# Row-maximum path of the attention phase: half-height causal-mask matmuls, head order of the block maxima, and the high/low split of the negated maxima moved after their transpose

A Trainium2 kernel in raw Bass, reviewed for correctness before it was run.

## The reference

~~~python
import numpy as np
import jax
import jax.numpy as jnp
def _softmax(x, axis=-1):
    return jax.nn.softmax(x, axis=axis)
def _gelu(x):
    return jax.nn.gelu(x, approximate=True)
def _silu(x):
    return jax.nn.silu(x)
def _sigmoid(x):
    return jax.nn.sigmoid(x)
def _layernorm(x, axis=-1, eps=1e-05):
    m = jnp.mean(x, axis=axis, keepdims=True)
    v = jnp.var(x, axis=axis, keepdims=True)
    return (x - m) / jnp.sqrt(v + eps)
def _scatter_add(tgt, idx, src, axis=0):
    return tgt.at[idx].add(src)
def _segment_sum(src, seg, n):
    return jax.ops.segment_sum(src, seg, n)
kernel_name = 'mk_seq_postln_d1_jaxref_r8_c61703'
def setup_inputs(seed: int=0):
    np.random.seed(seed)
    _w = jnp.asarray
    def _L0_attn_setup():
        import jax, jax.numpy as jnp
        import numpy as np
        D_MODEL = 256
        N_HEADS = 16
        HEAD_DIM = D_MODEL // N_HEADS
        ROPE_THETA = 10000.0
        BATCH = 2
        SEQ_LEN = 256
        def _apply_rope(x):
            S = x.shape[2]
            inv_freq = 1.0 / ROPE_THETA ** (jnp.arange(0, HEAD_DIM, 2, dtype=jnp.float32) / HEAD_DIM)
            t = jnp.arange(S, dtype=jnp.float32)
            freqs = jnp.outer(t, inv_freq)
            cos = jnp.cos(freqs)
            sin = jnp.sin(freqs)
            x1 = x[..., 0::2]
            x2 = x[..., 1::2]
            rot = jnp.stack([x1 * cos - x2 * sin, x1 * sin + x2 * cos], axis=-1)
            return rot.reshape(x.shape)
        key = jax.random.key(seed)
        ks = jax.random.split(key, 5)
        scale = 1.0 / np.sqrt(D_MODEL)
        x = jax.random.normal(ks[0], (BATCH, SEQ_LEN, D_MODEL), dtype=jnp.float32)
        Wq = jax.random.normal(ks[1], (D_MODEL, D_MODEL), dtype=jnp.float32) * scale
        Wk = jax.random.normal(ks[2], (D_MODEL, D_MODEL), dtype=jnp.float32) * scale
        Wv = jax.random.normal(ks[3], (D_MODEL, D_MODEL), dtype=jnp.float32) * scale
        Wo = jax.random.normal(ks[4], (D_MODEL, D_MODEL), dtype=jnp.float32) * scale
        return {'x': x, 'Wq': Wq, 'Wk': Wk, 'Wv': Wv, 'Wo': Wo}
    _L0_attn_in = _L0_attn_setup()
    def _L0_ffn_setup():
        import jax, jax.numpy as jnp
        import numpy as np
        def _sparsify_2to4(h):
            B, S, I = h.shape
            g = h.reshape(B, S, I // 4, 4)
            a = jnp.abs(g)
            _, idx = jax.lax.top_k(a, 2)
            pos = jnp.arange(4)
            mask = (pos == idx[..., 0:1]) | (pos == idx[..., 1:2])
            return (g * mask.astype(g.dtype)).reshape(B, S, I)
        key = jax.random.key(seed)
        k1, k2, k3, k4 = jax.random.split(key, 4)
        B, S, H, I = (4, 256, 256, 1024)
        x = jax.random.normal(k1, (B, S, H), dtype=jnp.float32)
        w_gate = jax.random.normal(k2, (H, I), dtype=jnp.float32) / np.sqrt(H)
        w_up = jax.random.normal(k3, (H, I), dtype=jnp.float32) / np.sqrt(H)
        w_down = jax.random.normal(k4, (I, H), dtype=jnp.float32) / np.sqrt(I)
        return {'x': x, 'w_gate': w_gate, 'w_up': w_up, 'w_down': w_down}
    _L0_ffn_in = _L0_ffn_setup()
    _d = {'L0_attn_x': _L0_attn_in['x'], 'L0_attn_Wq': _L0_attn_in['Wq'], 'L0_attn_Wk': _L0_attn_in['Wk'], 'L0_attn_Wv': _L0_attn_in['Wv'], 'L0_attn_Wo': _L0_attn_in['Wo'], 'L0_ffn_w_gate': _L0_ffn_in['w_gate'], 'L0_ffn_w_up': _L0_ffn_in['w_up'], 'L0_ffn_w_down': _L0_ffn_in['w_down']}
    _x0 = _d['L0_attn_x']
    _d['L0_attn_x'] = jax.random.normal(jax.random.fold_in(jax.random.key(seed), 1), (8, 512, 256), dtype=_x0.dtype)
    del _x0
    return _d
def reference(L0_attn_x, L0_attn_Wq, L0_attn_Wk, L0_attn_Wv, L0_attn_Wo, L0_ffn_w_gate, L0_ffn_w_up, L0_ffn_w_down):
    def _L0_attn_ref(x, Wq, Wk, Wv, Wo):
        import jax, jax.numpy as jnp
        import numpy as np
        D_MODEL = 256
        N_HEADS = 16
        HEAD_DIM = D_MODEL // N_HEADS
        ROPE_THETA = 10000.0
        BATCH = 2
        SEQ_LEN = 256
        def _apply_rope(x):
            S = x.shape[2]
            inv_freq = 1.0 / ROPE_THETA ** (jnp.arange(0, HEAD_DIM, 2, dtype=jnp.float32) / HEAD_DIM)
            t = jnp.arange(S, dtype=jnp.float32)
            freqs = jnp.outer(t, inv_freq)
            cos = jnp.cos(freqs)
            sin = jnp.sin(freqs)
            x1 = x[..., 0::2]
            x2 = x[..., 1::2]
            rot = jnp.stack([x1 * cos - x2 * sin, x1 * sin + x2 * cos], axis=-1)
            return rot.reshape(x.shape)
        B, S, _ = x.shape
        q = (x @ Wq.T).reshape(B, S, N_HEADS, HEAD_DIM).transpose(0, 2, 1, 3)
        k = (x @ Wk.T).reshape(B, S, N_HEADS, HEAD_DIM).transpose(0, 2, 1, 3)
        v = (x @ Wv.T).reshape(B, S, N_HEADS, HEAD_DIM).transpose(0, 2, 1, 3)
        q = _apply_rope(q)
        k = _apply_rope(k)
        scores = jnp.einsum('bhqd,bhkd->bhqk', q, k) / np.sqrt(HEAD_DIM).astype(np.float32)
        causal = jnp.tril(jnp.ones((S, S), dtype=bool))
        scores = jnp.where(causal, scores, -jnp.inf)
        attn = jax.nn.softmax(scores, axis=-1)
        out = jnp.einsum('bhqk,bhkd->bhqd', attn, v)
        out = out.transpose(0, 2, 1, 3).reshape(B, S, N_HEADS * HEAD_DIM)
        return out @ Wo.T
    def _L0_ffn_ref(x, w_gate, w_up, w_down):
        import jax, jax.numpy as jnp
        import numpy as np
        def _sparsify_2to4(h):
            B, S, I = h.shape
            g = h.reshape(B, S, I // 4, 4)
            a = jnp.abs(g)
            _, idx = jax.lax.top_k(a, 2)
            pos = jnp.arange(4)
            mask = (pos == idx[..., 0:1]) | (pos == idx[..., 1:2])
            return (g * mask.astype(g.dtype)).reshape(B, S, I)
        h = jax.nn.silu(jnp.einsum('bsh,hi->bsi', x, w_gate)) * jnp.einsum('bsh,hi->bsi', x, w_up)
        h_sparse = _sparsify_2to4(h)
        return jnp.einsum('bsi,ih->bsh', h_sparse, w_down)
    x = L0_attn_x
    x = _layernorm(x + _L0_attn_ref(x, L0_attn_Wq, L0_attn_Wk, L0_attn_Wv, L0_attn_Wo), axis=-1)
    x = _layernorm(x + _L0_ffn_ref(x, L0_ffn_w_gate, L0_ffn_w_up, L0_ffn_w_down), axis=-1)
    return x
_drawn_inputs = setup_inputs
def setup_inputs(seed=0):
    import zlib
    import numpy as np
    out = dict(_drawn_inputs(seed))
    spreads = {}
    factors = {}
    for name, (base, spread) in spreads.items():
        noise = np.random.default_rng([zlib.crc32(name.encode()), seed]).standard_normal(out[name].shape)
        drawn = base * np.exp(spread * noise) if base else spread * noise
        out[name] = jnp.asarray(drawn.astype(out[name].dtype))
    for name, factor in factors.items():
        out[name] = (out[name] * factor).astype(out[name].dtype)
    return out
~~~

## The kernel before

This version passed the check below.

Parts that the change does not touch are left out, as marked.

~~~python
from contextlib import ExitStack
import concourse.bass as bass
from concourse import mybir
f32 = mybir.dt.float32
f32r = mybir.dt.float32r
bf16 = mybir.dt.bfloat16
ALU = mybir.AluOpType
ACT = mybir.ActivationFunctionType
AX = mybir.AxisListType
P = 128
B, S, D = 8, 512, 256
H, DH = 16, 16
I = 1024
NT = S // P
NC = D // P
HH = H // 2
EPS = 1e-5
NEG = -1e30
G4 = 4
NG = H // G4
ROWS = 64
ROWS_MAX = 3 * DH
ROWS_EXP = 3 * DH + 2
SLOTS = 20
STEPS = 20
FILLS = 20
Q3, Q02, Q1 = range(3)
FILL_KIND = [(0, Q3), (0, Q02), (1, Q3), (1, Q02), (0, Q1)]
FILL_AT = -25
WTILE = [0, 2, 1, 3]
WIN = 3
FIRST = {Q3: 9, Q02: 2, Q1: 6}
MISC = [
# ... lines 34 to 37 left out
BANK = {(op, i): n % 3 for n, (op, i, _) in enumerate(MISC)}
T_PART = [0, 2, 1, 3]
V_FIRST, V_LAST = 0, 3
PV_FIRST_AT, PV_REST_AT = 3, 6
ROPE_AT = [-49, -49, -48, -47, -47, -46, -45, -45, -44, -44, -43, -43]
SPLIT_AT = [-54, -53]
QUARTER_AT = [-32, -30, -25, -20]
# ... lines 45 to 49 left out
LN_AT = [47, 48]
G_FROM, G_TO = -50, SLOTS * (B - 1) + 51
WARM_FROM, WARM, WARM_END = SLOTS * (B - 1), 2, 24
def slot_of(op, b, i):
# ... lines 54 to 60 left out
    return SLOTS * b + at
def batch_at(g, at):
    b, r = divmod(g - at, SLOTS)
    return b if r == 0 and 0 <= b < B else None
def batches_of(g, op, i, later=0):
    return [b for b in range(B) if slot_of(op, b, i) + later == g]
def misc_at(g):
# ... lines 68 to 76 left out
USES = bank_uses()
# ... lines 78 to 81 left out
class Shared:
    def __init__(self, nc, ctx):
        def sb(name, shape, dt=f32):
            return ctx.enter_context(nc.sbuf_tensor(name, shape, dt))
        def stack(pair):
            flat = pair[:].rearrange("p l c k q -> p (l c k q)")
            return flat.rearrange("p (hh n) -> p hh n", n=S)
# ... lines 89 to 94 left out
        self.x1_out = ctx.enter_context(nc.semaphore("x1_out"))
# ... lines 96 to 98 left out
        self.weights_in = ctx.enter_context(nc.semaphore("ffn_weights_in"))
        self.xr_in = ctx.enter_context(nc.semaphore("xr_in"))
        self.w_parts = ctx.enter_context(nc.semaphore("w_parts"))
# ... lines 102 to 109 left out
def attention_phase(nc, x, xT, wqkvT, woT, cos, sin, ffn_weights, q_parts, k_parts, x1, shared):
    ctx = ExitStack()
    with ctx:
        def sb(name, shape, dt=f32):
            return ctx.enter_context(nc.sbuf_tensor(name, shape, dt))
        def sem(name):
            return ctx.enter_context(nc.semaphore(name))
        wqkv_h = sb("wqkv_h", [P, NC, 3 * D], f32r)
        wqkv_l = sb("wqkv_l", [P, NC, 3 * D], f32r)
        wo_h = sb("wo_h", [P, NC, D], f32r)
        wo_l = sb("wo_l", [P, NC, D], f32r)
        cos_sb = sb("cos_sb", [P, NT, 2, DH])
        sin_sb = sb("sin_sb", [P, NT, 2, DH])
        ident = shared.ident
        ident_b = sb("ident_b", [P, P], bf16)
        mask_b = sb("mask_b", [P, 2, P], bf16)
        mhalf = sb("mhalf", [P, NT])
        ones = sb("ones", [2, S])
        xT_sb = shared.xT_sb
        xh = [shared.xh0, sb("xh1", [P, NC, S], f32r)]
        xl = [sb(f"xl{i}", [P, NC, S], f32r) for i in range(2)]
        qk_raw = shared.qk_raw
        rope_s = sb("rope_s", [P, 2 * D])
        qk_rot = shared.qk_rot
        part_h = sb("part_h", [P, 4, S], f32r)
        part_l = sb("part_l", [P, 4, S], f32r)
        q_st = [shared.q_st0, sb("q_st1", [P, HH, S], f32r)[:]]
        k_st = [shared.k_st0, sb("k_st1", [P, HH, S], f32r)[:]]
        v_sb = [shared.v_sb0, sb("v_sb1", [P, NT, H, 32])]
        bmax = sb("bmax", [P, H, NT * WIN])
        nmax = sb("nmax", [P, H, NT])
        nmax_h = sb("nmax_h", [P, H, NT], f32r)
        nmax2 = sb("nmax2", [P, NT, 2 * H])
        nmaxT = sb("nmaxT", [2 * H, S], f32r)
        prob0 = sb("prob0", [P, G4, S])
        prob13 = sb("prob13", [P, G4, S])
        prob2 = sb("prob2", [P, G4, 2 * P])
        oT_sb = [sb(f"oT_sb{i}", [P, NG, S]) for i in range(2)]
        rden = sb("rden", [P, NT, H, 1])
        attn = sb("attn", [P, NT, D])
        aT_h = sb("aT_h", [P, NC, S], f32r)
        aT_l = sb("aT_l", [P, NC, S], f32r)
        y_sb = shared.y_sb
# ... lines 153 to 157 left out
        mx_ps = ctx.enter_context(nc.psum_tensor("mx_ps", [P, 2, S], f32))
        ex_ps = ctx.enter_context(nc.psum_tensor("ex_ps", [P, 2, S], f32))
        pv_ps = ctx.enter_context(nc.psum_tensor("pv_ps", [P, S], f32))
        mi_ps = [ctx.enter_context(nc.psum_tensor(f"mi_ps{i}", [P, S], f32)) for i in range(3)]
# ... lines 162 to 173 left out
        mi_full = [sem(f"mi_full{i}") for i in range(3)]
        mi_ev = [sem(f"mi_ev{i}") for i in range(3)]
        rope = sem("rope")
        qkT_h = sem("qkT_h")
        spill = [sem(f"spill{i}") for i in range(2)]
        stack = [[sem(f"stack{par}{j}") for j in range(NG)] for par in range(2)]
        mx_done = sem("mx_done")
        mx_read = sem("mx_read")
        nm = sem("nm")
        nm_dma = sem("nm_dma")
        ex_done = sem("ex_done")
        ex_act = sem("ex_act")
        masked = sem("masked")
        pv_done = sem("pv_done")
        oT_ev = sem("oT_ev")
        rden_s = sem("rden_s")
        aT_hs = sem("aT_hs")
        stat = sem("stat")
        mv = sem("mv")
# ... lines 193 to 195 left out
        PER_SPILL, PER_STACK, PER_NM = 4 * 16, 8 * 16, 4 * 16
        PV_PER, MASKS, LN_PER = 2 * NG, 4 * NG, 4
        def bank_of(op, i):
            return mi_ps[BANK[op, i]]
        def wait_made(engine, op, b, i):
            engine.wait_ge(mi_full[BANK[op, i]], USES[op, b, i])
        def wait_evacuated(engine, op, b, i):
            engine.wait_ge(mi_ev[BANK[op, i]], USES[op, b, i])
        def fill_banks(b, f):
            return ex_ps if b == 0 and f % 2 else mx_ps
        raw_qk = prob0[:, 0:NC, :]
# ... lines 207 to 233 left out
        def _(sp):
# ... lines 235 to 239 left out
            for dst, src in ((cos_sb, cos), (sin_sb, sin)):
                sp.dma_start(dst[:], src.rearrange("(t p) a d -> p t a d", p=P)).then_inc(w_in, 16)
            sp.wait_ge(ones_s, 1)
            for par in range(2):
                for hp in range(2):
                    lo = ROWS * hp + ROWS_MAX
                    sp.dma_start(k_st[par][lo:lo + 2].bitcast(f32),
                                 ones[:, None, :].broadcast_to([2, HH, S])).then_inc(ones_in, 16)
            def load_xT(b):
                sp.wait_ge(x_split, 2 * b)
# ... lines 250 to 261 left out
            def fill_stack(b, j):
# ... lines 263 to 266 left out
                for dst, parts, places in ((q_st[b % 2], q_parts[b % 2], ((0, 0, 2 * DH), (2 * DH, DH, DH))),
                                           (k_st[b % 2], k_parts[b % 2], ((0, 0, DH), (DH, 0, 2 * DH)))):
                    for hp in range(2):
                        src = parts.rearrange("(hh hp) r n -> hp r hh n", hp=2)[hp]
                        for to, at, n in places:
                            lo = ROWS * hp + to
                            sp.dma_start(dst[lo:lo + n, hh].bitcast(f32), src[at:at + n, hh]).then_inc(stack[b % 2][j], 16)
            def place_maxima(b):
                wait_evacuated(sp, "nm", b, 0)
                if b >= 2:
                    sp.wait_ge(ex_done, STEPS * (b - 1))
                for hp in range(2):
                    for e in range(2):
                        row, at = HH * (2 * hp + e), ROWS * hp + ROWS_MAX + e
                        sp.dma_start(q_st[b % 2][at:at + 1].bitcast(f32),
                                     nmaxT[row:row + HH].bitcast(f32)).then_inc(nm_dma, 16)
            def load_x(b):
                if b > 0:
                    sp.wait_ge(x1_out, 16 * b)
                sp.dma_start(y_sb[:], x[b].rearrange("(t p) d -> p t d", p=P)).then_inc(x_in, 16)
            def store_x1(b):
                sp.wait_ge(ln, NT * (b + 1))
                sp.dma_start(x1[b].rearrange("(t p) d -> p t d", p=P), y_sb[:]).then_inc(x1_out, 16)
            def load_ffn_weights():
                sp.wait_ge(pv_done, PV_PER * (B - 1))
                for dst, src in zip(shared.raw_weights(), ffn_weights):
                    sp.dma_start(dst, src).then_inc(shared.weights_in, 16)
                sp.wait_ge(x1_out, 16)
                sp.dma_start(shared.xr(), x1[0].rearrange("(t p) d -> p t d", p=P)).then_inc(shared.xr_in, 16)
# ... lines 296 to 313 left out
                if (b := batch_at(g, 49)) is not None:
                    store_x1(b)
                if g == SLOTS * (B - 1) + 2:
                    load_ffn_weights()
        @block.gpsimd
        def _(pool):
            nc.gpsimd.memset(ident[:], 0.0).then_inc(const_s, 1)
            nc.gpsimd.memset(mask_b[:], 0.0).then_inc(const_s, 1)
            nc.gpsimd.memset(mhalf[:], -0.5).then_inc(const_s, 1)
            pool.wait_ge(const_s, 3)
            nc.gpsimd.affine_select(out=ident[:], in_=ident[:], compare_op=ALU.not_equal, fill=1.0, base=0,
                                    pattern=[[-1, P]], channel_multiplier=1).then_inc(const_s, 1)
            nc.gpsimd.affine_select(out=mask_b[:], in_=mask_b[:], compare_op=ALU.is_ge, fill=NEG, base=0,
                                    pattern=[[0, 2], [-1, P]], channel_multiplier=1).then_inc(const_s, 1)
            pool.wait_ge(const_s, 5)
            nc.gpsimd.tensor_copy(ident_b[:], ident[:]).then_inc(idb_s, 1)
            for i in range(2):
                nc.gpsimd.memset(v_sb[i][:], 1.0).then_inc(v_ones, 1)
            def split_high(b):
                pool.wait_ge(xT_in, 16 * (b + 1))
                if b >= 2:
                    wait_made(pool, "V", b - 2, V_LAST)
                nc.gpsimd.tensor_scalar(xh[b % 2][:], xT_sb[:], 1.0, None, ALU.mult).then_inc(x_split, 1)
            def split_low(b):
                pool.wait_ge(x_split, 2 * b + 1)
                nc.gpsimd.tensor_tensor(xl[b % 2][:], xT_sb[:], xh[b % 2][:].bitcast(f32),
                                        ALU.subtract).then_inc(x_split, 1)
            def keep_causal(block, n):
                nc.gpsimd.affine_select(out=block, in_=block, compare_op=ALU.is_ge, fill=0.0, base=0,
                                        pattern=[[0, n], [1, P]], channel_multiplier=-1).then_inc(masked, 1)
            def mask(b, n):
                s = n % 5
                if s in (1, 3, 4):
                    pool.wait_ge(ex_act, STEPS * b + n + 1)
                if s == 1:
                    keep_causal(prob0[:, :, 0:P], G4)
# ... lines 350 to 354 left out
            def layer_norm(b):
                pool.wait_ge(mv, NT * (b + 1))
                if b > 0:
                    pool.wait_ge(ln, NT * b)
                nc.gpsimd.tensor_scalar(vare[:], meanvar[:, :, 1], EPS, None, ALU.add).then_inc(rs, 1)
                pool.wait_ge(rs, LN_PER * b + 1)
                nc.gpsimd.tensor_tensor(rstd[:], vare[:], mhalf[:], ALU.pow).then_inc(rs, 1)
                pool.wait_ge(rs, LN_PER * b + 2)
                nc.gpsimd.tensor_tensor(mrstd[:], meanvar[:, :, 0], rstd[:], ALU.mult).then_inc(rs, 1)
                pool.wait_ge(rs, LN_PER * b + 3)
                nc.gpsimd.tensor_scalar(mrstd[:], mrstd[:], -1.0, None, ALU.mult).then_inc(rs, 1)
            split_high(1)
            split_low(1)
# ... lines 368 to 380 left out
        def _(act):
            act.wait_ge(xT_in, 16)
            nc.scalar.activation(xh[0][:], xT_sb[:], ACT.Copy).then_inc(x_split, 1)
            act.wait_ge(w_in, 5 * 16)
            nc.scalar.activation(wqkv_h[:, :, 0:S], raw_qk, ACT.Copy).then_inc(w_high, 1)
            nc.scalar.activation(wqkv_h[:, :, S:], raw_v, ACT.Copy).then_inc(w_high, 1)
            nc.scalar.activation(wo_h[:], raw_o, ACT.Copy).then_inc(w_high, 1)
            def ev_qk(b, t):
                wait_made(act, "QK", b, t)
                if NT * b + t >= 2:
                    act.wait_ge(rope, 3 * (NT * b + t - 2) + 2)
                nc.scalar.activation(qk_raw[:, t % 2, :], bank_of("QK", t)[:], ACT.Copy).then_inc(
                    mi_ev[BANK["QK", t]], 1)
            def ev_v(b, t):
# ... lines 395 to 399 left out
                nc.scalar.activation(v_sb[b % 2][:, t, :, 0:DH],
                                     bank_of("V", t)[:, 0:D].rearrange("p (h d) -> p h d", h=H),
                                     ACT.Copy).then_inc(mi_ev[BANK["V", t]], 1)
            def high_qkT(b, i):
                wait_made(act, "T", b, i)
                if b > 0 and i % 2 == 0:
                    act.wait_ge(spill[i // 2], PER_SPILL * b)
                nc.scalar.activation(part_h[:, i, :], bank_of("T", i)[:], ACT.Copy).then_inc(qkT_h, 1)
            def ev_nm(b):
                wait_made(act, "nm", b, 0)
                if b > 0:
                    act.wait_ge(nm_dma, PER_NM * b)
                nc.scalar.activation(nmaxT[:], bank_of("nm", 0)[0:2 * H, :], ACT.Copy).then_inc(
                    mi_ev[BANK["nm", 0]], 1)
            def high_aT(b, c):
                wait_made(act, "aT", b, c)
                if b > 0:
                    wait_made(act, "Wo", b - 1, 1)
                nc.scalar.activation(aT_h[:, c, :], bank_of("aT", c)[:], ACT.Copy).then_inc(aT_hs, 1)
            def exp_step(b, n):
                j, s = divmod(n, 5)
                act.wait_ge(ex_done, STEPS * b + n + 1)
                before = PV_PER * b + 2 * j
                if before:
                    act.wait_ge(pv_done, before - 1 if s < 2 else before)
                out = (prob0[:, 0:2, :], prob0[:, 2:4, :], prob13[:, 0:2, :], prob13[:, 2:4, :],
                       prob2[:].rearrange("p (hp r) n -> p hp (r n)", hp=2))[s]
                nc.scalar.activation(out, ex_ps[:], ACT.Exp).then_inc(ex_act, 1)
            def ev_oT(b, j):
                act.wait_ge(pv_done, PV_PER * b + 2 * j + 2)
                if j == 0 and b > 1:
                    for t in range(NT):
                        wait_made(act, "O", b - 2, t)
                nc.scalar.activation(oT_sb[b % 2][:, j, :], pv_ps[:], ACT.Copy).then_inc(oT_ev, 1)
            def apply_norm(b, u):
                act.wait_ge(rs, LN_PER * (b + 1))
# ... lines 436 to 451 left out
                        high_aT(b, i)
                for j in range(NG):
                    if (b := batch_at(g, 5 * j + PV_REST_AT)) is not None:
                        ev_oT(b, j)
                for u in range(2):
                    if (b := batch_at(g, LN_AT[u])) is not None:
                        apply_norm(b, u)
        @block.vector
        def _(dve):
            nc.vector.memset(ones[:], 1.0).then_inc(ones_s, 1)
            nc.vector.memset(bmax[:], NEG).then_inc(bmax_set, 1)
            dve.wait_ge(x_split, 1)
            nc.vector.tensor_tensor(xl[0][:], xT_sb[:], xh[0][:].bitcast(f32), ALU.subtract).then_inc(x_split, 1)
            dve.wait_ge(w_high, 1)
            nc.vector.tensor_tensor(wqkv_l[:, :, 0:S], raw_qk, wqkv_h[:, :, 0:S].bitcast(f32),
                                    ALU.subtract).then_inc(w_low, 1)
            dve.wait_ge(w_high, 2)
            nc.vector.tensor_tensor(wqkv_l[:, :, S:], raw_v, wqkv_h[:, :, S:].bitcast(f32),
                                    ALU.subtract).then_inc(w_low, 1)
            dve.wait_ge(w_high, 3)
            nc.vector.tensor_tensor(wo_l[:], raw_o, wo_h[:].bitcast(f32), ALU.subtract).then_inc(w_low, 1)
            def block_max(b, f):
                j, (pair, kind) = f // 5, FILL_KIND[f % 5]
                dve.wait_ge(mx_done, FILLS * b + f + 1)
                if b == 0 and f == 0:
                    dve.wait_ge(bmax_set, 1)
                at = FIRST[kind]
                if kind == Q1:
                    out = bmax[:, 4 * j:4 * j + 4, at:at + 2].rearrange("p (r hp) n -> p hp r n", hp=2)
                    src = fill_banks(b, f)[:].rearrange("p hp (r n k) -> p hp r n k", r=2, n=2)
                else:
                    n = {Q3: 1, Q02: 4}[kind]
                    head = 4 * j + 2 * pair
                    out = bmax[:, head:head + 2, at:at + n]
                    src = fill_banks(b, f)[:].rearrange("p hp (n k) -> p hp n k", n=n)
                nc.vector.tensor_reduce(out=out, in_=src, axis=AX.X, op=ALU.max).then_inc(mx_read, 1)
            def negate_max(b):
                dve.wait_ge(mx_read, FILLS * (b + 1))
                nc.vector.tensor_reduce(out=nmax[:], in_=bmax[:].rearrange("p h (w s) -> p h w s", w=NT),
                                        axis=AX.X, op=ALU.max, negate=True).then_inc(nm, 1)
                dve.wait_ge(nm, 4 * b + 1)
                nc.vector.tensor_copy(nmax_h[:], nmax[:]).then_inc(nm, 1)
                dve.wait_ge(nm, 4 * b + 2)
                if b > 0:
                    wait_made(dve, "nm", b - 1, 0)
                view = nmax2[:].rearrange("p w (hp e hh) -> p e hp hh w", hp=2, e=2)
                src = [a.rearrange("p (hh hp) w -> p hp hh w", hp=2) for a in (nmax[:], nmax_h[:].bitcast(f32))]
                nc.vector.tensor_copy(view[:, 0], src[1]).then_inc(nm, 1)
                nc.vector.tensor_tensor(view[:, 1], src[0], src[1], ALU.subtract).then_inc(nm, 1)
            def low_qkT(b, i):
                dve.wait_ge(qkT_h, NT * b + i + 1)
                if b > 0 and i % 2 == 0:
                    dve.wait_ge(spill[i // 2], PER_SPILL * b)
                nc.vector.tensor_tensor(part_l[:, i, :], bank_of("T", i)[:], part_h[:, i, :].bitcast(f32),
                                        ALU.subtract).then_inc(mi_ev[BANK["T", i]], 1)
            def normalise(b, t):
                o = bank_of("O", t)[:].rearrange("p (h c) -> p h c", h=H)
                wait_made(dve, "O", b, t)
# ... lines 510 to 516 left out
            def low_aT(b, c):
                dve.wait_ge(aT_hs, NC * b + c + 1)
                nc.vector.tensor_tensor(aT_l[:, c, :], bank_of("aT", c)[:], aT_h[:, c, :].bitcast(f32),
                                        ALU.subtract).then_inc(mi_ev[BANK["aT", c]], 1)
            def residual(b, u):
                wait_made(dve, "Wo", b, u)
                dve.wait_ge(x_in, 16 * (b + 1))
                y = y_sb[:, 2 * u:2 * u + 2, :]
                nc.vector.tensor_tensor(y, bank_of("Wo", u)[:].rearrange("p (t d) -> p t d", t=2), y,
                                        ALU.add).then_inc(mi_ev[BANK["Wo", u]], 1)
            def statistics(b, u):
                wait_evacuated(dve, "Wo", b, u)
# ... lines 529 to 544 left out
            def split_ffn_weight(n):
# ... lines 546 to 550 left out
                dve.wait_ge(shared.w_parts, 2 * n + 1)
                nc.vector.tensor_tensor(low, raw, high.bitcast(f32), ALU.subtract).then_inc(shared.w_parts, 1)
            for g in range(G_FROM, G_TO):
                b, f = divmod(g - FILL_AT, SLOTS)
# ... lines 555 to 557 left out
                    negate_max(b)
                for t in range(NT):
                    for b in batches_of(g, "QK", t):
                        if b < 2:
                            for k in range(3):
                                rope_op(dve, nc.vector, b, 3 * t + k)
                for i in range(4):
                    for b in batches_of(g, "T", i, later=1):
                        low_qkT(b, i)
                for t in range(NT):
                    for b in batches_of(g, "O", t, later=1):
                        normalise(b, t)
                for c in range(NC):
                    for b in batches_of(g, "aT", c, later=1):
                        low_aT(b, c)
                for u in range(2):
                    for b in batches_of(g, "Wo", u, later=1):
                        residual(b, u)
                        statistics(b, u)
# ... lines 577 to 581 left out
        def _(pe):
            def start_bank(op, b, i):
                before = USES[op, b, i] - 1
                if before:
                    pe.wait_ge(mi_ev[BANK[op, i]], before)
                return bank_of(op, i)
            def three_terms(out, lh, ll, rh, rl):
# ... lines 589 to 610 left out
            def transpose_qk(b, i):
                out, n = start_bank("T", b, i), T_PART[i]
                if i == 0:
                    pe.wait_ge(rope, 3 * NT * (b + 1))
                for t in range(NT):
                    last = nc.tensor.transpose(out[:, P * t:P * t + P], qk_rot[:, t, P * n:P * n + P], ident[:])
                last.then_inc(mi_full[BANK["T", i]], 1)
            def transpose_maxima(b):
                out = start_bank("nm", b, 0)
                pe.wait_ge(nm, 4 * (b + 1))
                for w, t in enumerate(WTILE):
                    last = nc.tensor.transpose(out[0:2 * H, P * t:P * t + P], nmax2[:, w, :], ident[:])
                last.then_inc(mi_full[BANK["nm", 0]], 1)
            def output_heads(b, t):
                out = start_bank("O", b, t)
                if t == 0:
                    pe.wait_ge(oT_ev, NG * (b + 1))
                for j in range(NG):
                    last = nc.tensor.transpose(out[:, P * j:P * j + P], oT_sb[b % 2][:, j, P * t:P * t + P], ident[:])
                last.then_inc(mi_full[BANK["O", t]], 1)
            def output_transposes(b, c):
                out = start_bank("aT", b, c)
# ... lines 633 to 635 left out
                for t in range(NT):
                    last = nc.tensor.transpose(out[:, P * t:P * t + P], attn[:, t, P * c:P * c + P], ident[:])
                last.then_inc(mi_full[BANK["aT", c]], 1)
            def output_product(b, u):
                out = start_bank("Wo", b, u)
# ... lines 641 to 645 left out
                for v in range(2):
                    tok = slice(P * (2 * u + v), P * (2 * u + v) + P)
                    last = three_terms(out[:, D * v:D * v + D], lambda c: aT_h[:, c, tok], lambda c: aT_l[:, c, tok],
                                       lambda c: wo_h[:, c, :], lambda c: wo_l[:, c, :])
                last.then_inc(mi_full[BANK["Wo", u]], 1)
            def max_masks(b, f):
                kind = FILL_KIND[f % 5][1]
                before = FILLS * b + f - (1 if b == 0 else 0)
                if before > 0:
                    pe.wait_ge(mx_read, before)
                first, step = {Q3: (3, 1), Q02: (0, 3), Q1: (1, 2)}[kind]
                for hp in range(2):
                    diagonals = fill_banks(b, f)[:, hp, :].rearrange("p (n k) -> p n k", n=NT)[:, first:NT:step, :]
                    nc.tensor.matmul(diagonals, ident_b[:], mask_b[:, 0:1 if kind == Q3 else 2, :], start=True,
                                     stop=False, skip_group_check=True)
            def max_scores(b, f):
                j, (pair, kind) = f // 5, FILL_KIND[f % 5]
                hh, par = 2 * j + pair, b % 2
                if f % 5 == 0:
                    pe.wait_ge(stack[b % 2][f // 5], PER_STACK * (b // 2 + 1))
                def scores(at, hh, qt):
                    for hp in range(2):
                        rows = slice(ROWS * hp, ROWS * hp + ROWS_MAX)
                        last = nc.tensor.matmul(fill_banks(b, f)[:, hp, at:at + (qt + 1) * P],
# ... lines 670 to 682 left out
            def score_step(b, n):
# ... lines 684 to 687 left out
                if n == 0:
                    pe.wait_ge(nm_dma, PER_NM * (b + 1))
                    pe.wait_ge(ones_in, 4 * 16)
                def scores(at, hh, kt):
                    for hp in range(2):
                        rows = slice(ROWS * hp, ROWS * hp + ROWS_EXP)
# ... lines 694 to 719 left out
            def pv_rest(b, j):
                pe.wait_ge(masked, MASKS * b + 4 * j + 4)
                pv_product(b, j, 1, lambda g: prob13[:, g, 0:3 * P])
                pv_product(b, j, 3, lambda g: prob13[:, g, 3 * P:])
                pv_product(b, j, 2, lambda g: prob2[:, 2 * (g % 2) + g // 2, :]).then_inc(pv_done, 1)
            def stay_warm(n):
                pe.wait_ge(mx_read, FILLS * B)
                for _ in range(n):
                    nc.tensor.matmul(mx_ps[:, 0, :], wqkv_h[:, 0, 0:P], wqkv_h[:, 0, 0:S], start=True, stop=True)
            pe.wait_ge(idb_s, 1)
            for g in range(G_FROM, G_TO):
                b, f = divmod(g - FILL_AT, SLOTS)
                if 0 <= b < B:
                    max_scores(b, f)
                if 0 <= g < SLOTS * B:
                    score_step(g // SLOTS, g % SLOTS)
                for j in range(NG):
                    if (b := batch_at(g, 5 * j + PV_FIRST_AT)) is not None:
                        pv_first(b, j)
# ... lines 739 to 761 left out
NK = I // P
HALVES = NK // 4
CMP = 10
HIGHS = 2 * HALVES
LN_STEPS = 4
DOWN_AFTER = {5: (0,), 6: (1,), 7: (2, 3)}
XT_AFTER = {1: 0, 5: 1}
def ffn_phase(nc, x1, out, shared):
    ctx = ExitStack()
    with ctx:
        def sb(name, shape, dt=f32):
            return ctx.enter_context(nc.sbuf_tensor(name, shape, dt))
        def sem(name):
            return ctx.enter_context(nc.semaphore(name))
        def ps(name, shape):
            return ctx.enter_context(nc.psum_tensor(name, shape, f32))
# ... lines 778 to 834 left out
        def _(sp):
# ... lines 836 to 838 left out
            def load_y(b, par):
                sp.dma_start(y_sb[par], x1[b].rearrange("(t p) d -> p t d", p=P)).then_inc(y_in, 16)
            def iteration(b, par, X=True, Dn=True):
                if Dn and not (isinstance(b, int) and b == B - 1):
                    sp.wait_ge(y_in, 16 * (b + 1))
# ... lines 844 to 861 left out
        @block.gpsimd
        def _(pool):
            nc.gpsimd.memset(mhalf[:], -0.5).then_inc(const_s, 1)
            pool.wait_ge(const_s, 1)
            def low_hm(b, par):
                pool.wait_ge(hm_hs, HIGHS * b + 2)
                nc.gpsimd.tensor_tensor(hm_l[par][:, 0:4, :], h[0][:], hm_h[par][:, 0:4, :].bitcast(f32),
                                        ALU.subtract).then_inc(hm_ls[0], 1)
            def layer_norm(b, par):
                wait_apart(pool, spare_pool, mv, NT * (b + 1))
                nc.gpsimd.tensor_scalar(vare[:], meanvar[par][:, :, 1], EPS, None, ALU.add).then_inc(rs, 1)
                pool.wait_ge(rs, LN_STEPS * b + 1)
                nc.gpsimd.tensor_tensor(rstd[par][:], vare[:], mhalf[:], ALU.pow).then_inc(rs, 1)
                pool.wait_ge(rs, LN_STEPS * b + 2)
                nc.gpsimd.tensor_tensor(mrstd[par][:], meanvar[par][:, :, 0], rstd[par][:], ALU.mult).then_inc(rs, 1)
                wait_apart(pool, spare_pool, rs, LN_STEPS * b + 3)
                nc.gpsimd.tensor_scalar(mrstd[par][:], mrstd[par][:], -1.0, None, ALU.mult).then_inc(rs, 1)
            low_hm(0, 0)
            with pool.Fori(0, 3) as i:
# ... lines 881 to 888 left out
        def _(act):
            raw = shared.raw_weights()
            def high_down(a):
                nc.scalar.activation(wd_h[:, 4 * a:4 * a + 4, :].rearrange("p k d -> p (k d)"), raw[2 + a],
                                     ACT.Copy).then_inc(w_high, 1)
            def high_x(b, c, par):
                act.wait_ge(xt_done, NC * b + c + 1)
                nc.scalar.activation(xh[par][:, c, :], x_bank(b, c), ACT.Copy).then_inc(xt_h, 1)
            def silu(b, k):
                act.wait_ge(g_done, NK * b + k + 1)
# ... lines 899 to 906 left out
            def high_hm(b, a, par):
                for r in range(2):
                    act.wait_ge(cmp_s, CMP * (HALVES * b + a) + 9 + r)
                    nc.scalar.activation(hm_h[par][:, 4 * a + 2 * r:4 * a + 2 * r + 2, :], h[a][:, 2 * r:2 * r + 2, :],
                                         ACT.Copy).then_inc(hm_hs, 1)
            def apply_norm(b, par):
                act.wait_ge(rs, LN_STEPS * (b + 1))
                for t in range(NT):
                    nc.scalar.activation(y_sb[par][:, t, :], y_sb[par][:, t, :], ACT.Identity, bias=mrstd[par][:, t:t + 1],
                                         scale=rstd[par][:, t:t + 1]).then_inc(ln, 1)
            def iteration(b, par, G=True, X=True, Dn=True, norm=True):
                if G:
                    for k in range(NK):
# ... lines 920 to 949 left out
        def _(dve):
            raw = shared.raw_weights()
            def low_down(a):
                dve.wait_ge(w_high, 1 + a)
                nc.vector.tensor_tensor(wd_l[:, 4 * a:4 * a + 4, :].rearrange("p k d -> p (k d)"), raw[2 + a],
                                        wd_h[:, 4 * a:4 * a + 4, :].rearrange("p k d -> p (k d)").bitcast(f32),
                                        ALU.subtract).then_inc(w_low, 1)
            def low_x(b, c, par):
                dve.wait_ge(xt_h, NC * b + c + 1)
                nc.vector.tensor_tensor(xl[par][:, c, :], x_bank(b, c), xh[par][:, c, :].bitcast(f32),
                                        ALU.subtract).then_inc(xt_l, 1)
            def product(b, k):
                dve.wait_ge(silu_s, NK * b + k + 1)
# ... lines 963 to 967 left out
            def compare(b, a, q):
                base = CMP * (HALVES * b + a)
                m = mag[:].rearrange("p (r e) n -> p r e n", r=2)
                if q == 0:
                    dve.wait_ge(mag_s, HALVES * b + a + 1)
                    if not (isinstance(b, int) and b == 0 and a == 0):
                        dve.wait_ge(cmp_s, base)
                    nc.vector.tensor_tensor(ext[:, 1:3, :], m[:, :, 0], m[:, :, 1], ALU.max).then_inc(cmp_s, 1)
                    nc.vector.tensor_tensor(ext[:, 0:4:3, :], m[:, :, 0], m[:, :, 1], ALU.min).then_inc(cmp_s, 1)
                elif q == 1:
                    nc.vector.tensor_tensor(win[:, :, 0], m[:, :, 0], m[:, :, 1], ALU.is_ge).then_inc(cmp_s, 1)
                    dve.wait_ge(cmp_s, base + 3)
                    nc.vector.tensor_scalar(win[:, :, 1], win[:, :, 0], -1.0, 1.0, ALU.mult,
                                            ALU.add).then_inc(cmp_s, 1)
                    nc.vector.tensor_tensor(lim[:, 0:2, :], ext[:, 0:2, :], ext[:, 2:4, :],
                                            ALU.is_ge).then_inc(cmp_s, 1)
                    dve.wait_ge(cmp_s, base + 5)
                    nc.vector.tensor_scalar(lim[:, 2:4, :], lim[:, 0:2, :], -1.0, 1.0, ALU.mult,
                                            ALU.add).then_inc(cmp_s, 1)
                elif q == 2:
                    dve.wait_ge(cmp_s, base + 6)
                    nc.vector.tensor_tensor(win[:], win[:], lim[:, 1:3, None, :].broadcast_to([P, 2, 2, S]),
                                            ALU.min).then_inc(cmp_s, 1)
                    dve.wait_ge(cmp_s, base + 7)
                    nc.vector.tensor_tensor(win[:], win[:], lim[:, 0:4:3, None, :].broadcast_to([P, 2, 2, S]),
                                            ALU.max).then_inc(cmp_s, 1)
                else:
                    dve.wait_ge(cmp_s, base + 8)
                    for r in range(2):
                        nc.vector.tensor_tensor(h[a][:, 2 * r:2 * r + 2, :], h[a][:, 2 * r:2 * r + 2, :],
                                                win[:, r], ALU.mult).then_inc(cmp_s, 1)
            def low_hm(b, par):
                for r in range(2):
                    k = 4 + 2 * r
                    dve.wait_ge(hm_hs, HIGHS * b + 3 + r)
                    nc.vector.tensor_tensor(hm_l[par][:, k:k + 2, :], h[1][:, 2 * r:2 * r + 2, :],
                                            hm_h[par][:, k:k + 2, :].bitcast(f32), ALU.subtract).then_inc(hm_ls[1], 1)
            def residual(b, t, par):
                dve.wait_ge(d_done, NT * b + t + 1)
# ... lines 1007 to 1131 left out
def build(nc, x, xT, wqkvT, woT, wg, wu, wd, cos, sin, out):
    q_parts = nc.dram_tensor("q_parts", (2, H, 2 * DH, S), f32, kind="Internal").ap()
    k_parts = nc.dram_tensor("k_parts", (2, H, 2 * DH, S), f32, kind="Internal").ap()
    x1 = nc.dram_tensor("x1", (B, S, D), f32, kind="Internal").ap()
# ... lines 1136 to 1142 left out
def kernel(**inputs):
# ... lines 1144 to 1163 left out
    args = [nc.dram_tensor(n, v.shape, mybir.dt.from_np(v.dtype), kind="ExternalInput").ap()
            for n, v in arrays.items()]
    out = nc.dram_tensor("out", (B, S, D), f32, kind="ExternalOutput").ap()
# ... lines 1167 to 1170 left out
~~~

## The change

The change shortens the work around the softmax row maximum. The causal mask goes in through 64-row matmuls that use the same row tile and bank as the score products. `bmax` is kept in (half, head) order so that `nmax` can be transposed directly. The high/low split then happens on the transposed `[16, 512]` result: ScalarE writes `nmaxT_h` and VectorE writes `nmaxT_l`. This removes three VectorE operations and several buffers, and `ones` borrows the rows of `nmaxT_l` before their first real use.

~~~diff
--- before.py
+++ after.py
@@ -120,12 +120,11 @@
         wo_l = sb("wo_l", [P, NC, D], f32r)
         cos_sb = sb("cos_sb", [P, NT, 2, DH])
         sin_sb = sb("sin_sb", [P, NT, 2, DH])
         ident = shared.ident
-        ident_b = sb("ident_b", [P, P], bf16)
+        half_id = sb("half_id", [P, 2, P], bf16)
         mask_b = sb("mask_b", [P, 2, P], bf16)
         mhalf = sb("mhalf", [P, NT])
-        ones = sb("ones", [2, S])
         xT_sb = shared.xT_sb
         xh = [shared.xh0, sb("xh1", [P, NC, S], f32r)]
         xl = [sb(f"xl{i}", [P, NC, S], f32r) for i in range(2)]
         qk_raw = shared.qk_raw
@@ -135,13 +134,13 @@
         part_l = sb("part_l", [P, 4, S], f32r)
         q_st = [shared.q_st0, sb("q_st1", [P, HH, S], f32r)[:]]
         k_st = [shared.k_st0, sb("k_st1", [P, HH, S], f32r)[:]]
         v_sb = [shared.v_sb0, sb("v_sb1", [P, NT, H, 32])]
-        bmax = sb("bmax", [P, H, NT * WIN])
+        bmax = sb("bmax", [P, 2, HH, NT * WIN])
         nmax = sb("nmax", [P, H, NT])
-        nmax_h = sb("nmax_h", [P, H, NT], f32r)
-        nmax2 = sb("nmax2", [P, NT, 2 * H])
-        nmaxT = sb("nmaxT", [2 * H, S], f32r)
+        nmaxT_h = sb("nmaxT_h", [H, S], f32r)
+        nmaxT_l = sb("nmaxT_l", [H, S], f32r)
+        ones = nmaxT_l[0:2].bitcast(f32)
         prob0 = sb("prob0", [P, G4, S])
         prob13 = sb("prob13", [P, G4, S])
         prob2 = sb("prob2", [P, G4, 2 * P])
         oT_sb = [sb(f"oT_sb{i}", [P, NG, S]) for i in range(2)]
@@ -179,8 +178,9 @@
         stack = [[sem(f"stack{par}{j}") for j in range(NG)] for par in range(2)]
         mx_done = sem("mx_done")
         mx_read = sem("mx_read")
         nm = sem("nm")
+        nm_h = sem("nm_h")
         nm_dma = sem("nm_dma")
         ex_done = sem("ex_done")
         ex_act = sem("ex_act")
         masked = sem("masked")
@@ -276,11 +276,11 @@
                 if b >= 2:
                     sp.wait_ge(ex_done, STEPS * (b - 1))
                 for hp in range(2):
                     for e in range(2):
-                        row, at = HH * (2 * hp + e), ROWS * hp + ROWS_MAX + e
+                        at, maxima = ROWS * hp + ROWS_MAX + e, (nmaxT_h, nmaxT_l)[e]
                         sp.dma_start(q_st[b % 2][at:at + 1].bitcast(f32),
-                                     nmaxT[row:row + HH].bitcast(f32)).then_inc(nm_dma, 16)
+                                     maxima[HH * hp:HH * hp + HH].bitcast(f32)).then_inc(nm_dma, 16)
             def load_x(b):
                 if b > 0:
                     sp.wait_ge(x1_out, 16 * b)
                 sp.dma_start(y_sb[:], x[b].rearrange("(t p) d -> p t d", p=P)).then_inc(x_in, 16)
@@ -319,15 +319,22 @@
         def _(pool):
             nc.gpsimd.memset(ident[:], 0.0).then_inc(const_s, 1)
             nc.gpsimd.memset(mask_b[:], 0.0).then_inc(const_s, 1)
             nc.gpsimd.memset(mhalf[:], -0.5).then_inc(const_s, 1)
-            pool.wait_ge(const_s, 3)
+            nc.gpsimd.memset(half_id[:], 0.0).then_inc(const_s, 1)
+            pool.wait_ge(const_s, 4)
             nc.gpsimd.affine_select(out=ident[:], in_=ident[:], compare_op=ALU.not_equal, fill=1.0, base=0,
                                     pattern=[[-1, P]], channel_multiplier=1).then_inc(const_s, 1)
-            nc.gpsimd.affine_select(out=mask_b[:], in_=mask_b[:], compare_op=ALU.is_ge, fill=NEG, base=0,
-                                    pattern=[[0, 2], [-1, P]], channel_multiplier=1).then_inc(const_s, 1)
-            pool.wait_ge(const_s, 5)
-            nc.gpsimd.tensor_copy(ident_b[:], ident[:]).then_inc(idb_s, 1)
+            for hp in range(2):
+                rows = slice(ROWS * hp, ROWS * hp + ROWS)
+                pool.wait_ge(const_s, 5)
+                if hp:
+                    pool.wait_ge(idb_s, 2)
+                nc.gpsimd.affine_select(out=mask_b[rows], in_=mask_b[rows], compare_op=ALU.is_ge, fill=NEG, base=0,
+                                        pattern=[[0, 2], [-1, P]], channel_multiplier=1).then_inc(idb_s, 1)
+                nc.gpsimd.affine_select(out=half_id[rows], in_=half_id[rows], compare_op=ALU.not_equal, fill=1.0,
+                                        base=0, pattern=[[ROWS, 2], [-1, P]], channel_multiplier=1).then_inc(idb_s, 1)
+            pool.wait_ge(idb_s, 4)
             for i in range(2):
                 nc.gpsimd.memset(v_sb[i][:], 1.0).then_inc(v_ones, 1)
             def split_high(b):
                 pool.wait_ge(xT_in, 16 * (b + 1))
@@ -408,10 +415,9 @@
             def ev_nm(b):
                 wait_made(act, "nm", b, 0)
                 if b > 0:
                     act.wait_ge(nm_dma, PER_NM * b)
-                nc.scalar.activation(nmaxT[:], bank_of("nm", 0)[0:2 * H, :], ACT.Copy).then_inc(
-                    mi_ev[BANK["nm", 0]], 1)
+                nc.scalar.activation(nmaxT_h[:], bank_of("nm", 0)[0:H, :], ACT.Copy).then_inc(nm_h, 1)
             def high_aT(b, c):
                 wait_made(act, "aT", b, c)
                 if b > 0:
                     wait_made(act, "Wo", b - 1, 1)
@@ -457,9 +463,9 @@
                     if (b := batch_at(g, LN_AT[u])) is not None:
                         apply_norm(b, u)
         @block.vector
         def _(dve):
-            nc.vector.memset(ones[:], 1.0).then_inc(ones_s, 1)
+            nc.vector.memset(ones, 1.0).then_inc(ones_s, 1)
             nc.vector.memset(bmax[:], NEG).then_inc(bmax_set, 1)
             dve.wait_ge(x_split, 1)
             nc.vector.tensor_tensor(xl[0][:], xT_sb[:], xh[0][:].bitcast(f32), ALU.subtract).then_inc(x_split, 1)
             dve.wait_ge(w_high, 1)
@@ -476,29 +482,29 @@
                 if b == 0 and f == 0:
                     dve.wait_ge(bmax_set, 1)
                 at = FIRST[kind]
                 if kind == Q1:
-                    out = bmax[:, 4 * j:4 * j + 4, at:at + 2].rearrange("p (r hp) n -> p hp r n", hp=2)
+                    out = bmax[:, :, 2 * j:2 * j + 2, at:at + 2]
                     src = fill_banks(b, f)[:].rearrange("p hp (r n k) -> p hp r n k", r=2, n=2)
                 else:
                     n = {Q3: 1, Q02: 4}[kind]
-                    head = 4 * j + 2 * pair
-                    out = bmax[:, head:head + 2, at:at + n]
+                    out = bmax[:, :, 2 * j + pair, at:at + n]
                     src = fill_banks(b, f)[:].rearrange("p hp (n k) -> p hp n k", n=n)
                 nc.vector.tensor_reduce(out=out, in_=src, axis=AX.X, op=ALU.max).then_inc(mx_read, 1)
             def negate_max(b):
                 dve.wait_ge(mx_read, FILLS * (b + 1))
-                nc.vector.tensor_reduce(out=nmax[:], in_=bmax[:].rearrange("p h (w s) -> p h w s", w=NT),
-                                        axis=AX.X, op=ALU.max, negate=True).then_inc(nm, 1)
-                dve.wait_ge(nm, 4 * b + 1)
-                nc.vector.tensor_copy(nmax_h[:], nmax[:]).then_inc(nm, 1)
-                dve.wait_ge(nm, 4 * b + 2)
                 if b > 0:
                     wait_made(dve, "nm", b - 1, 0)
-                view = nmax2[:].rearrange("p w (hp e hh) -> p e hp hh w", hp=2, e=2)
-                src = [a.rearrange("p (hh hp) w -> p hp hh w", hp=2) for a in (nmax[:], nmax_h[:].bitcast(f32))]
-                nc.vector.tensor_copy(view[:, 0], src[1]).then_inc(nm, 1)
-                nc.vector.tensor_tensor(view[:, 1], src[0], src[1], ALU.subtract).then_inc(nm, 1)
+                nc.vector.tensor_reduce(out=nmax[:], in_=bmax[:].rearrange("p hp hh (w s) -> p (hp hh) w s", w=NT),
+                                        axis=AX.X, op=ALU.max, negate=True).then_inc(nm, 1)
+            def low_nm(b):
+                dve.wait_ge(nm_h, b + 1)
+                if b > 0:
+                    dve.wait_ge(nm_dma, PER_NM * b)
+                else:
+                    dve.wait_ge(ones_in, 4 * 16)
+                nc.vector.tensor_tensor(nmaxT_l[:], bank_of("nm", 0)[0:H, :], nmaxT_h[:].bitcast(f32),
+                                        ALU.subtract).then_inc(mi_ev[BANK["nm", 0]], 1)
             def low_qkT(b, i):
                 dve.wait_ge(qkT_h, NT * b + i + 1)
                 if b > 0 and i % 2 == 0:
                     dve.wait_ge(spill[i // 2], PER_SPILL * b)
@@ -563,8 +569,10 @@
                                 rope_op(dve, nc.vector, b, 3 * t + k)
                 for i in range(4):
                     for b in batches_of(g, "T", i, later=1):
                         low_qkT(b, i)
+                for b in batches_of(g, "nm", 0, later=1):
+                    low_nm(b)
                 for t in range(NT):
                     for b in batches_of(g, "O", t, later=1):
                         normalise(b, t)
                 for c in range(NC):
@@ -616,11 +624,11 @@
                     last = nc.tensor.transpose(out[:, P * t:P * t + P], qk_rot[:, t, P * n:P * n + P], ident[:])
                 last.then_inc(mi_full[BANK["T", i]], 1)
             def transpose_maxima(b):
                 out = start_bank("nm", b, 0)
-                pe.wait_ge(nm, 4 * (b + 1))
+                pe.wait_ge(nm, b + 1)
                 for w, t in enumerate(WTILE):
-                    last = nc.tensor.transpose(out[0:2 * H, P * t:P * t + P], nmax2[:, w, :], ident[:])
+                    last = nc.tensor.transpose(out[0:H, P * t:P * t + P], nmax[:, :, w], ident[:])
                 last.then_inc(mi_full[BANK["nm", 0]], 1)
             def output_heads(b, t):
                 out = start_bank("O", b, t)
                 if t == 0:
@@ -653,12 +661,15 @@
                 before = FILLS * b + f - (1 if b == 0 else 0)
                 if before > 0:
                     pe.wait_ge(mx_read, before)
                 first, step = {Q3: (3, 1), Q02: (0, 3), Q1: (1, 2)}[kind]
-                for hp in range(2):
-                    diagonals = fill_banks(b, f)[:, hp, :].rearrange("p (n k) -> p n k", n=NT)[:, first:NT:step, :]
-                    nc.tensor.matmul(diagonals, ident_b[:], mask_b[:, 0:1 if kind == Q3 else 2, :], start=True,
-                                     stop=False, skip_group_check=True)
+                n = 1 if kind == Q3 else 2
+                for half in range(2):
+                    for hp in range(2):
+                        rows = slice(ROWS * hp, ROWS * hp + ROWS)
+                        blocks = fill_banks(b, f)[:, hp, :].rearrange("p (n k) -> p n k", n=NT)[:, first:NT:step, ROWS * half:]
+                        nc.tensor.matmul(blocks, half_id[rows, half, :], mask_b[rows, 0:n, 0:P - ROWS * half],
+                                         start=half == 0, stop=False, skip_group_check=True)
             def max_scores(b, f):
                 j, (pair, kind) = f // 5, FILL_KIND[f % 5]
                 hh, par = 2 * j + pair, b % 2
                 if f % 5 == 0:
@@ -725,9 +736,9 @@
             def stay_warm(n):
                 pe.wait_ge(mx_read, FILLS * B)
                 for _ in range(n):
                     nc.tensor.matmul(mx_ps[:, 0, :], wqkv_h[:, 0, 0:P], wqkv_h[:, 0, 0:S], start=True, stop=True)
-            pe.wait_ge(idb_s, 1)
+            pe.wait_ge(idb_s, 4)
             for g in range(G_FROM, G_TO):
                 b, f = divmod(g - FILL_AT, SLOTS)
                 if 0 <= b < B:
                     max_scores(b, f)
~~~

## The check

The check is the build for the chip, then a run in the instruction-level simulator with its race detector on. The run must end, and the outputs must be finite and agree with the reference within bounds. The ways it can end:

A. it passes
B. a data race: two accesses to the same memory (SBUF, PSUM or DRAM) that nothing orders, a PSUM bank conflict among them
C. a semaphore race: a wait that different increments can meet, or an increment or clear that is not ordered with a wait and can change what the wait sees
D. deadlock or hang: instructions wait on each other for ever, whether the build finds the cycle, the simulator stops, or the run times out
E. NaN or inf turns up in an output or on the way
F. wrong values: finite, but they differ from the reference by more than the check allows
G. a read of memory that was never written or still holds another tile's data, or an access out of bounds
H. the build refuses the kernel: no space, an operand or instruction that the hardware rules do not allow, or a check of the builder such as low-precision accumulation
I. the chip stops the program with an error

## The review, before the run

**Mask matmuls.** `half_id[64*hp+p, half, k]` is 1 at `k = p + 64*half`, and `mask_b[64*hp+p, :, k]` is NEG for `k > p`. Half 0 writes all 128 columns of each diagonal block and masks rows 0–63. Half 1 adds onto columns 64–127 and masks rows 64–127. Together they give the full triangle.

`start=half == 0` clears each bank once. Half 1 lands only where half 0 set the written-bits, so it accumulates, as the Trainium skill's PSUM page states. Row tile `hp` writes only bank `hp`, so two row tiles never share a bank. Shapes agree: `[64, n, 128-64*half]` against `blocks`.

If `affine_select` counted absolute partitions, `hp=1` would lose part of its mask. That would only raise the softmax shift, which cancels in the division.

**Constants.** Four memsets bring `const_s` to 4 and the `ident` select brings it to 5. The four later selects bring `idb_s` to 4, and PE waits for 4. Safe.

**Head order.** `bmax[:, :, 2*j+pair, at:at+n]` is `[P,2,n]`, and the Q1 form is `[P,2,2,2]`. Both match their sources. Rows `8*hp+hh` of the transpose match `maxima[HH*hp:HH*hp+HH]`.

**nm bank.** PE fills it and ACT reads it, incrementing `nm_h`. DVE waits `nm_h >= b+1`, reads it, and increments `mi_ev` once. There is still one evacuation per use, and SP and PE still wait on `mi_ev`. The two readers are ordered, so there is no bank conflict.

**nmaxT_h, nmaxT_l, ones.** Both writers wait for `PER_NM * b`, which is four DMAs of 16 per batch. For batch 0, `dve.wait_ge(ones_in, 4 * 16)` holds the overwrite until the ones DMAs have landed. Safe.

**nmax.** `wait_made(dve, "nm", b - 1, 0)` precedes the overwrite, and PE waits `nm >= b+1`. Safe.

**Space.** SBUF per partition falls by about 512 bytes: `ones`, `nmax_h` and `nmax2` go, while `nmaxT_l` and 256 bytes of `half_id` come. One semaphore is added.

**Deadlock.** `low_nm` sits one slot after the transpose, as `low_qkT` does for "T". The fills PE needs to reach that slot are read earlier in DVE order. No cycle is visible, although the slot of "nm" lies in omitted lines.

**bmax across batches: the least trusted place.** Fills run back to back, 20 fills in 20 slots. `negate_max(b)` therefore has to read all of `bmax` between `block_max(b, 19)` and `block_max(b+1, 0)`, and the latter overwrites slot 9 of head pair 0.

In the old version `dve.wait_ge(nm, 4*b + 1)` stood right after the reduce, for the sake of the copy. It also held every later `bmax` write until the reduce had finished. The new `negate_max` ends with `.then_inc(nm, 1)` and DVE never waits on `nm`.

The other wait in the way is `mx_done >= 20*(b+1)+1`. PE raises it after `mx_read >= 20*(b+1)`, which `block_max(b, 19)` meets before `negate_max` runs. PE's wait on `nm` is in `transpose_maxima(b)`. The last fill is at slot -6 and the next batch's first fill at -5, and `max_scores` comes first in a slot. For a transpose at -5 or later, which comes after that product, no chain covers fill 0 of the next batch.

What remains is program order on one engine. The Trainium skill's VectorE page shows that program order fails for read-after-write; it does not settle write-after-read. The kernel itself does not rely on program order. `compare` waits `dve.wait_ge(cmp_s, base)`, whose visible purpose is the reuse of `win` after the last two multiplies. `block_max` waits `bmax_set` before writing over the memset. A detector that orders accesses only through completions would report the reduce's read against the next write.

Numerics are equivalent: the same value is split, now after an fp32 transpose. No unwritten PSUM is read, since four transposes fill all 512 columns of the 16 rows.

Chances: A 40%, B 47%, C 2%, D 3%, E 1%, F 2%, G 1%, H 3%, I 1%.

Forecast: B

## The result

The version failed with a data race.

~~~text
RaceCondition: Single-core race (core 0)
WRITE(bmax) without proper synchronization with prior op READ(bmax) which is DVE instruction #85, but this WRITE is only synchronized with DVE instructions through #84.
Prior Instruction I-2246 : DVE TensorReduce wait:S[mi_full2]>=8 out=[dt.float32@nmax_set:[[64, 128], [1, 64]]] in=[dt.float32@bmax_set:[[192, 128], [3, 64], [1, 3]]] op=AluOpType.max axis=AxisListType.X negate=True  update:S[nm]++1
Current Instruction I-2248 : DVE TensorReduce wait:S[mx_done]>=41 out=[dt.float32@bmax_set+9:[[192, 128], [96, 2]]] in=[dt.float32@mx_ps_set:[[1024, 128], [512, 2], [1, 512]]] op=AluOpType.max axis=AxisListType.X  update:S[mx_read]++1
~~~

## The repair

A later version passed the same check. Against the failing version:

~~~diff
--- before.py
+++ after.py
@@ -475,18 +475,20 @@
             nc.vector.tensor_tensor(wqkv_l[:, :, S:], raw_v, wqkv_h[:, :, S:].bitcast(f32),
                                     ALU.subtract).then_inc(w_low, 1)
             dve.wait_ge(w_high, 3)
             nc.vector.tensor_tensor(wo_l[:], raw_o, wo_h[:].bitcast(f32), ALU.subtract).then_inc(w_low, 1)
             def block_max(b, f):
                 j, (pair, kind) = f // 5, FILL_KIND[f % 5]
                 dve.wait_ge(mx_done, FILLS * b + f + 1)
                 if b == 0 and f == 0:
                     dve.wait_ge(bmax_set, 1)
+                elif f == 0:
+                    dve.wait_ge(nm, b)
                 at = FIRST[kind]
                 if kind == Q1:
                     out = bmax[:, :, 2 * j:2 * j + 2, at:at + 2]
                     src = fill_banks(b, f)[:].rearrange("p hp (r n k) -> p hp r n k", r=2, n=2)
                 else:
                     n = {Q3: 1, Q02: 4}[kind]
                     out = bmax[:, :, 2 * j + pair, at:at + n]
                     src = fill_banks(b, f)[:].rearrange("p hp (n k) -> p hp n k", n=n)
                 nc.vector.tensor_reduce(out=out, in_=src, axis=AX.X, op=ALU.max).then_inc(mx_read, 1)
~~~

## Why

**The fault.** `negate_max(b)` reads all of `bmax` with a VectorE `tensor_reduce`. The next batch's `block_max` writes into the same `bmax`. Both run on VectorE, and after the change nothing in the chain of waits of the reported pair says that the read has finished.

In the old version the reduce was followed by `dve.wait_ge(nm, 4 * b + 1)`. That wait was there so the following copy could read `nmax`. It also kept every later VectorE instruction, including the next `block_max`, behind the completed reduce. The change moves the high/low split after the transpose, so the copy and its wait disappear. `negate_max` now ends with the reduce and its `.then_inc(nm, 1)`.

**From code to message.** The current instruction waits `S[mx_done]>=41`. `block_max` waits for `FILLS * b + f + 1`, so 41 means b = 2, f = 0. It is a Q3 fill, and it writes at `FIRST[Q3]`, which is the `+9` in the output.

The prior instruction is the negating reduce, with a wait on `mi_full2`. A negating reduce comes only from `negate_max` in the lines shown, and it has a wait on `mi_full` only for b > 0, through `wait_made(dve, "nm", b - 1, 0)`. Before `block_max(2, 0)` that leaves `negate_max(1)`.

What `mx_done >= 41` proves follows from PE. For that fill `max_masks` waits `mx_read >= 20*2 + 0 = 40`. The 40th increment comes from `block_max(1, 19)`, which stands before `negate_max(1)` in VectorE order, because `negate_max(1)` itself waits for `mx_read >= 40`. The chain therefore reaches the last fill of batch 1 and stops one instruction short of the reduce. That fits "only synchronized with DVE instructions through #84" while the reduce is #85.

**The repair.** The added lines are `elif f == 0:` and `dve.wait_ge(nm, b)`. `nm` is raised once per `negate_max`, only on completion and only by VectorE. `nm >= b` therefore means that reduces 0 to b-1 are finished. Fills 1 to 19 of the batch stand behind that wait in VectorE order, so one wait per batch covers them all.

This is a real ordering of the write after the read, not a silencing of the check. It adds no cycle, because `negate_max(b - 1)` precedes the wait on the same engine. The repair contains nothing else, so the mask matmuls, the head order, `low_nm` and the borrowed `ones` rows passed the check unchanged.

**Not settled.** The report names batches 1 and 2, not `negate_max(0)` and `block_max(1, 0)`. Some other VectorE work and wait may stand between the first pair, since `rope_op` runs on VectorE for b < 2, but the lines shown do not establish it.

## On a chip

Harm on a chip is not shown: the Trainium skill's VectorE page measures same-engine read-after-write going wrong without a semaphore, but gives no case of a write overtaking an earlier instruction's read. By the code, the overwriting reduce takes 512 elements per output before it can write, while the earlier reduce has only 192 elements per partition to read, so a wrong value looks unlikely; this is inference and was not run.

## The review in hindsight

The forecast was right, and the named place was the place that failed. The deciding step was asking what the removed wait had done besides its evident job: "It also held every later `bmax` write until the reduce had finished." The review then followed `mx_done` back through PE to `mx_read` and found that the chain ends at `block_max(b, 19)`, which agrees with the tool's #84 against #85.

The remaining doubt, 40% for A, was whether same-engine program order would be accepted for a write after a read. The review answered it from the kernel's own habit, citing `dve.wait_ge(cmp_s, base)` in `compare` and the wait on `bmax_set` in `block_max`. The second is the closer witness: `dve.wait_ge(bmax_set, 1)` orders two VectorE writes of this very buffer.

One small gap is that the slots it worked with, -6 and -5, are those of batches 0 and 1. The reported pair is one batch later, and the review gave no reason why the first pair might be covered.

## What to carry to other kernels

When an edit deletes a wait along with the instruction it served, list everything that stood behind that wait on the same engine, and find what now orders each item. Check buffers reused across trips for write-after-read as well as read-after-write: this checker did not accept program order on VectorE as ordering. Follow a semaphore back to the exact increment that satisfies it, because a chain that ends one instruction before the reader does not cover the reader.
